# A change to a kernel

A Trainium2 kernel in raw Bass. Each change is traced through the code before it is run; then its result is given, and at the end why.

## The inputs

From the reference program:

~~~python
kernel_name = 'mk_early_fusion_d1_tok_img512_r4_a5b0e1'
~~~

The reference program's inputs, by name, type and shape:

~~~text
x: float32 [8, 32, 32, 29]
txt: float32 [8, 512, 128]
L0_tok_W: float32 [29, 128]
L0_attn_gamma: float32 [128]
L0_attn_beta: float32 [128]
L0_attn_Wq: float32 [128, 128]
L0_attn_bq: float32 [128]
L0_attn_Wk: float32 [128, 128]
L0_attn_bk: float32 [128]
L0_attn_Wv: float32 [128, 128]
L0_attn_bv: float32 [128]
L0_attn_Wpos: float32 [128, 128]
L0_attn_u_bias: float32 [8, 16]
L0_attn_v_bias: float32 [8, 16]
L0_attn_Wo: float32 [128, 128]
L0_attn_bo: float32 [128]
L0_ffn_Wr: float32 [128, 8]
L0_ffn_br: float32 [8]
L0_ffn_W1: float32 [8, 128, 512]
L0_ffn_W2: float32 [8, 128, 512]
L0_ffn_W3: float32 [8, 512, 128]
~~~

## The kernel

This version passes the check below. Parts that the changes do not touch are left out, as marked.

~~~python
from contextlib import ExitStack
import numpy as np
import concourse.bass as bass
from concourse import mybir
F32 = mybir.dt.float32
F16 = mybir.dt.float16
I32 = mybir.dt.int32
U32 = mybir.dt.uint32
ACT = mybir.ActivationFunctionType
ALU = mybir.AluOpType
AX = mybir.AxisListType
ds = bass.ds
P = 128
B = 8
S_IMG, S_TXT = 1024, 512
S = S_IMG + S_TXT
D = 128
NH, DH = 8, 16
UNITS = B * NH
F_IN = 29
NE = 8
HID = 512
CH = 512
NT = S // P
NC = S // CH
TC = CH // P
# ... lines 27 to 33 stand in the diff
QSCALE = float(1.0 / np.sqrt(np.float32(D)))
WSCALE = 64.0
# ... lines 36 to 42 stand in the diff
class Chain:
    def __init__(self, eng, sem, base=0):
        self.eng, self.sem, self.base, self.n = eng, sem, base, 0
    def add(self, ins):
        ins.then_inc(self.sem, 1)
        self.n += 1
    def settle(self):
        self.eng.wait_ge(self.sem, self.base + self.n)
    def settle_apart(self):
        self.settle()
        self.eng.sem_inc(self.sem, 1)
# ... lines 54 to 56 left out
def setup_block(nc, ctx, io, g):
    with ExitStack() as c:
        def sb(name, shape, dt=F32):
            return c.enter_context(nc.sbuf_tensor(name, shape, dt))
        def sem(name):
            return ctx.enter_context(nc.semaphore(name))
# ... lines 63 to 72 left out
        s_in, s_wt, s_rb, s_chain, s_wp, s_out, s_bd = (
            sem(n) for n in ("su_in", "su_wt", "su_rb", "su_chain", "su_wp", "su_out", "su_bd"))
        loads = [
# ... lines 76 to 82 left out
        with nc.Block() as block:
            @block.sync
            def _(sp):
# ... lines 86 to 88 left out
                for part, w in enumerate((wph, wpl, wph)):
                    rows = slice(part * DH, (part + 1) * DH)
                    sp.dma_start(io.WP3[0:NH, rows, :], w[:, :, :].rearrange("p a k -> p (a k)")).then_inc(s_out, 16)
                    sp.dma_start(io.WP3[NH, rows, :], w[0:DH, :, :].rearrange("p a k -> p (a k)")).then_inc(s_out, 16)
                sp.wait_ge(s_out, 16 * 6)
            @block.tensor
            def _(pe):
                pe.wait_ge(s_in, 16 * len(loads))
# ... lines 97 to 104 left out
            def _(dve):
                ch = Chain(dve, s_chain)
                dve.wait_ge(s_in, 16 * len(loads))
# ... lines 108 to 110 left out
                half = D // 2
# ... lines 112 to 120 left out
                dve.tensor_scalar(bd[:, :], hm[:, :], tmp[:, 2:3], None, ALU.mult).then_inc(s_bd, 1)
# ... lines 122 to 126 left out
def embed_block(nc, ctx, io, g):
    def kept(name, shape, dt=F32):
        return ctx.enter_context(nc.sbuf_tensor(name, shape, dt))
# ... lines 130 to 135 left out
    with ExitStack() as c:
        def sb(name, shape, dt=F32):
            return c.enter_context(nc.sbuf_tensor(name, shape, dt))
        def bank(name):
            return c.enter_context(nc.psum_tensor(name, [P, CH], F32))
        def sem(name):
            return ctx.enter_context(nc.semaphore(name))
# ... lines 143 to 167 left out
        s_out = [sem(f"em_out_stored{p}") for p in range(2)]
        links = 2 * (2 * NT + 3)
# ... lines 170 to 176 left out
        with nc.Block() as block:
            @block.sync
            def _(sp):
                def load(b):
                    sp.dma_start(x8[:, :, :], io.x[ds(b, 1)].rearrange("o a c f -> (o a c) f").rearrange(
                        "(t p) f -> p t f", p=P)).then_inc(s_x, 16)
                    sp.dma_start(h[:, 8:12, :], io.txt[ds(b, 1)].rearrange("o s d -> (o s) d").rearrange(
                        "(t p) d -> p t d", p=P)).then_inc(s_x, 16)
                def turn(b, p, nth, ahead, here):
# ... lines 186 to 193 left out
                    if here:
                        sp.wait_ge(s_lo, NC * (b + 2))
                        for t, parts in ((0, (hi[p], hi[p], lo[p])), (1, (hi[p], lo[p], hi[p]))):
                            dst = io.QK[ds(NH * b, NH), t, :, :]
                            for part, w in enumerate(parts):
                                sp.dma_start(dst[:, part * DH:(part + 1) * DH, :], w[:, t, :]).then_inc(s_out[p], 16)
                        sp.wait_ge(s_vs, NC * (b + 1) + 1)
                        sp.dma_start(io.VS[ds(NH * b, NH)].rearrange("h p n -> p h n"),
                                     vals[p][:, :, :, :].rearrange("p h t w -> p h (t w)")).then_inc(s_out[p], 16)
# ... lines 203 to 206 left out
                for p in range(2):
                    sp.sem_inc(s_out[p], 16 * 7)
                all_turns(sp, turn)
                for p in range(2):
                    sp.wait_ge(s_out[p], 16 * 7 * (B // 2 + 1))
            @block.gpsimd
            def _(pool):
# ... lines 214 to 229 left out
            def _(pe):
# ... lines 231 to 266 left out
            def _(act):
                act.sem_inc(s_full, 1)
                def turn(b, p, nth, ahead, here):
# ... lines 270 to 275 left out
                    if here:
                        for k in range(NC):
# ... lines 278 to 281 left out
                            act.activation(xn[:, cols], b_z[:, :], ACT.Identity, bias=g.beta[:, 0:1],
                                           scale=g.gamma[:, 0:1]).then_inc(s_xn, 1)
# ... lines 284 to 289 left out
                            for dst in (full, hi[p]):
                                act.activation(dst[:, 0, cols], b_q[:, :], ACT.Identity, bias=g.bqs[:, 0:1],
                                               scale=QSCALE)
# ... lines 293 to 296 left out
            def _(dve):
# ... lines 298 to 302 left out
                def turn(b, p, nth, ahead, here):
# ... lines 304 to 325 left out
                    dve.sem_inc(s_h0, 1)
                    for n, (src, dst) in enumerate(((h, z), (z, z2[1 - p]))):
# ... lines 328 to 343 left out
                        dve.sem_inc(s_z if n else s_hread, 1)
# ... lines 345 to 351 left out
    after = {"R": (5, 7, 9), "RC": (7, 9, 11), "X": (10, 12, 14, 16), "XC": (11, 13, 15, 17), "EV": (14, 26),
             "PV": (5, 9, 13, 17, 21, 25, 29), "NM": (32,), "GUARD": (34,)}
# ... lines 354 to 356 left out
        for _ in range(min(count, NT * NC - m)):
# ... lines 358 to 377 left out
LINKS_PREP = 2 * 4
def attend_block(nc, ctx, io, g):
    with ExitStack() as c:
        def sb(name, shape, dt=F32):
            return c.enter_context(nc.sbuf_tensor(name, shape, dt))
        def bank(name):
            return c.enter_context(nc.psum_tensor(name, [P, CH], F32))
        def sem(name):
            return ctx.enter_context(nc.semaphore("at_" + name))
        def pair(name, shape, dt=F32):
            return [sb(f"{name}{p}", shape, dt) for p in range(2)]
# ... lines 389 to 408 left out
        s_nm, s_guard, s_blank = sem("nm"), sem("guard"), sem("blank_rows")
        s_cxout, s_cxfree, s_apart = sem("cx_stored"), sem("cx_free"), sem("apart")
        s_sums, s_copied, s_cx, s_vchain, s_af, s_ah, s_dt, s_hi = (sem(n) for n in ("sums", "context_copied", "context", "vector_chain", "turned", "turned_hi", "diag", "diag_hi"))
        order = unit_order()
# ... lines 413 to 448 left out
        def turned(pe, k, p, use):
            pe.wait_ge(s_sread, use + 1)
# ... lines 451 to 454 left out
        def diagonal(pe, j, p, use):
            pe.wait_ge(s_sread, use + 1)
# ... lines 457 to 464 left out
        def premax(pe, m, p, v):
# ... lines 466 to 468 left out
            rows = slice(t * P, (t + 1) * P)
# ... lines 470 to 482 left out
            for i, (x, y, w, r, rows_out) in enumerate(pieces):
                ins = pe.matmul(out[0:rows_out, x - lo:y - lo], w, r, start=False, stop=(i == len(pieces) - 1))
            ins.then_inc(s_pre, 1)
        def turns(eng, body, batch_end):
            with eng.Fori(0, B) as b:
                with eng.Fori(0, NH // HEADS) as hp:
                    for n in range(HEADS):
                        p, head = n % 2, hp * HEADS + n
# ... lines 491 to 497 stand in the diff
            def _(sp):
                def load(q, v, head):
                    sp.dma_start(k3[q][0:PART, :], io.QK[ds(v, 1), 1].rearrange("o r s -> (o r) s")).then_inc(s_load[q], 16)
                    sp.dma_start(q3[q][0:PART, :], io.QK[ds(v, 1), 0].rearrange("o r s -> (o r) s")).then_inc(s_load[q], 16)
                    sp.dma_start(wp3[q][0:PART, :], io.WP3[ds(head, 1)].rearrange("o r s -> (o r) s")).then_inc(s_load[q], 16)
                    sp.dma_start(vo[q][:, :], io.VS[ds(v, 1)].rearrange("o r s -> (o r) s")).then_inc(s_load[q], 16)
                def guard(q, use):
                    sp.wait_ge(s_sread, use + SHARED + 1)
                    sp.dma_start(q3[q][GUARD_ROW:P, :], nmh[:, :]).then_inc(s_guard, 16)
                blank_rows = io.XS.rearrange("(u a r) d -> u a (r d)", u=UNITS, a=16)
                sp.wait_ge(s_clear, 2)
                load(0, 0, 0)
                sp.dma_start(io.QK[UNITS], io.QK[0]).then_inc(s_ahead, 16)
# ... lines 511 to 522 stand in the diff
            @block.tensor
            def _(pe):
                pe.sem_inc(s_pv, 2)
                pe.wait_ge(g.s_tables, 16 * 5)
                def step(kind, n, p, u, q, v, loads, use):
# ... lines 528 to 531 left out
                    elif kind == "R":
                        if n == 0:
                            pe.wait_ge(s_load[q], loads * 64)
                        turned(pe, n, q, use + n)
                    elif kind == "X":
                        if n < NC:
                            pe.wait_ge(s_a, v * NC + n + 1)
                        diagonal(pe, n, q, use + 3 + n)
                    elif kind == "PRE":
                        if n % 9 == 0:
                            pe.wait_ge(s_dg, v * 4 + n // 9 + 1)
                        premax(pe, n, q, v)
                    elif kind == "GUARD":
                        pe.wait_ge(s_nm, v + 1)
                        pe.wait_ge(s_sread, use + 8)
# ... lines 547 to 553 stand in the diff
                    pe.wait_ge(s_evac, (b + 1) * (NH * NC) + 1)
                    pe.wait_ge(s_sread, b * SHARED_B + SHARED * (NH + 1) + 1)
                    for k in range(NC):
                        for what in (1, 0):
                            if k:
# ... lines 559 to 567 left out
            def _(act):
                act.sem_inc(s_exp, 3)
                act.sem_inc(s_cxfree, 1)
                act.wait_ge(s_clear, 8)
                def leading(kind, n, q, v):
                    if kind == "RC":
                        act.wait_ge(s_af, v * NC + n + 1)
                        act.activation(ah[q][:, n * CH + 1:(n + 1) * CH + 1], af[:, n, :], ACT.Identity).then_inc(s_ah, 1)
                    elif kind == "XC":
                        act.wait_ge(s_dt, v * 4 + n + 1)
                        act.activation(dgh[q][:, 3 * n:3 * n + 3, :], dt[:, n, :].rearrange("p (t x) -> p t x", t=3),
# ... lines 579 to 585 stand in the diff
                            act.wait_ge(s_score, u * STEPS + n + 1)
                            if n % TC == 0:
                                act.wait_ge(s_pv, u * GROUPS + n // TC + 1)
                            act.activation(pt[:, (4 * ((GROUPS * p + n // TC) % 2)) + n % TC, :], score[n % 3][:, :],
                                           ACT.Exp).then_inc(s_exp, 1)
                def batch_end(b):
                    act.wait_ge(s_cxfree, b + 1)
                    for k in range(NC):
                        cols = slice(k * CH, (k + 1) * CH)
                        act.wait_ge(s_sums, b * NC + k + 1)
                        act.activation(sums[:, cols], shared[1][:, :], ACT.Identity).then_inc(s_copied, 1)
                        act.wait_ge(s_shared, b * SHARED_B + SHARED * (NH + 1) + k + 1)
                        act.activation(cx[:, cols], shared[0][:, :], ACT.Identity).then_inc(s_copied, 1)
                    act.wait_ge(s_copied, (b + 1) * (2 * NC))
                    act.sem_inc(s_sread, NC)
                turns(act, body, batch_end)
            @block.vector
            def _(dve):
# ... lines 604 to 614 left out
                dve.sem_inc(s_sread, 1)
                dve.sem_inc(s_max, 2)
                dve.sem_inc(s_evac, 1)
                dve.wait_ge(g.s_tables, 16 * 5)
                def step(ch, kind, n, p, u, q, v, use, head):
                    if kind == "R":
                        cols = slice(n * CH, (n + 1) * CH)
                        dve.wait_ge(s_shared, use + n + 1)
                        dve.scalar_tensor_tensor(ta[:, n, :], shared[0][:, :], g.rb[:, 0, head], rot[:, 0, cols],
                                                 ALU.add, ALU.mult)
                        dve.scalar_tensor_tensor(tb[:, n, :], shared[1][:, :], g.rb[:, 1, head], rot[:, 1, cols],
                                                 ALU.add, ALU.mult).then_inc(s_sread, 1)
                    elif kind == "X":
                        dve.wait_ge(s_shared, use + 3 + n + 1)
# ... lines 629 to 634 left out
                        dve.wait_ge(s_sread, use + 3 + n + 2)
                        dve.sem_inc(s_dt, 1)
# ... lines 637 to 643 left out
                    elif kind == "GUARD":
                        dve.wait_ge(s_shared, use + 8)
                        dve.tensor_copy(nmh[:, :], shared[0][0:NT, 0:P]).then_inc(s_sread, 1)
                    elif kind == "EV":
                        k = n
                        dve.wait_ge(s_pv, u * GROUPS + 3 * k + 3 + 2)
                        dve.tensor_copy(osb[:, ds(head[1], 1), k * CH:(k + 1) * CH].rearrange("p o s -> p (o s)"),
                                        o_bank[:, :]).then_inc(s_evac, 1)
                ch = Chain(dve, s_vchain)
# ... lines 653 to 659 stand in the diff
                        step(ch, kind, n, p, u, q, v, use, h)
                def batch_end(b):
                    for k in range(NC):
                        cols = slice(k * CH, (k + 1) * CH)
# ... lines 664 to 666 left out
                        dve.tensor_tensor(cx[:, cols], cx[:, cols], sums[:, cols], ALU.mult).then_inc(s_cx, 1)
                turns(dve, body, batch_end)
            @block.gpsimd
            def _(pool):
                def step(kind, n, q, v, use):
                    if kind == "R":
                        pool.wait_ge(s_sread, use + n + 2)
                        pool.tensor_tensor(af[:, n, :], ta[:, n, :], tb[:, n, :], ALU.add).then_inc(s_af, 1)
                    elif kind == "RC":
                        cols = slice(n * CH + 1, (n + 1) * CH + 1)
                        pool.wait_ge(s_ah, v * NC + n + 1)
                        pool.tensor_tensor(al[q][:, cols], af[:, n, :], ah[q][:, cols], ALU.subtract).then_inc(s_a, 1)
                    elif kind == "XC":
                        pool.wait_ge(s_hi, v * 4 + n + 1)
                        pool.tensor_tensor(dgl[q][:, 3 * n:3 * n + 3, :], dt[:, n, :].rearrange("p (t x) -> p t x", t=3),
                                           dgh[q][:, 3 * n:3 * n + 3, :], ALU.subtract).then_inc(s_dg, 1)
# ... lines 683 to 689 stand in the diff
                    pool.wait_ge(s_cx, (b + 1) * (2 * NC))
                    pool.sem_inc(s_apart, 1)
                    pool.dma_start(io.CT[ds(b, 1)].rearrange("o p s -> (o p) s"), cx[:, :]).then_inc(s_cxout, 16)
                    pool.wait_ge(s_cxout, 16 * (b + 1))
                    pool.sem_inc(s_cxfree, 1)
                turns(pool, body, batch_end)
                pool.wait_ge(s_apart, B)
def project_block(nc, ctx, io, g):
    with ExitStack() as c:
        def sb(name, shape, dt=F32):
            return c.enter_context(nc.sbuf_tensor(name, shape, dt))
        def bank(name):
            return c.enter_context(nc.psum_tensor(name, [P, CH], F32))
        def sem(name):
            return ctx.enter_context(nc.semaphore("pr_" + name))
# ... lines 705 to 714 left out
        s_const, s_o, s_hb, s_h1, s_var, s_std, s_xn, s_xt, s_xts, s_lg, s_lgr, s_chain = (
            sem(n) for n in ("const", "o_ready", "h_bias", "h1_done", "var", "std", "xn_done", "xt_ready",
                             "xt_copied", "logit_ready", "logit_read", "chain"))
        s_in, s_out = ([sem(f"{n}{k}") for k in range(NC)] for n in ("in", "stored"))
        links = 4
# ... lines 720 to 729 left out
        with nc.Block() as block:
            @block.sync
            def _(sp):
# ... lines 733 to 737 left out
                def load(b, k):
                    sp.dma_start(ct[k][:, :], contexts[ds(b, 1), k].rearrange("o p s -> (o p) s")).then_inc(s_in[k], 16)
                    sp.dma_start(h0[k][:, :, :], tokens[ds(b, 1), k].rearrange(
                        "o p t d -> (o p) t d")).then_inc(s_in[k], 16)
                def turn(r, k, nth, has):
                    if has(NC + 1) and has(1):
                        sp.wait_ge(s_h1, r + 2)
                        load(nth + 1 + (k == NC - 1), (k + 1) % NC)
                    if has(0):
                        sp.wait_ge(s_xn, r + 1)
                        sp.dma_start(io.H1[ds(r, 1)].rearrange("o p n -> (o p) n"),
                                     h1[k][:, :, :].rearrange("p t d -> p (t d)")).then_inc(s_out[k], 16)
                        sp.dma_start(io.XN[ds(r, 1)].rearrange("o p n -> (o p) n"),
                                     xn[k][:, :, :].rearrange("p t d -> p (t d)")).then_inc(s_out[k], 16)
                for k in range(NC):
                    sp.sem_inc(s_out[k], 32)
                    load(0, k)
                all_turns(sp, turn)
                for k in range(NC):
                    sp.wait_ge(s_out[k], 32 * (B + 1))
            @block.gpsimd
            def _(pool):
                pool.wait_ge(s_const, 48)
                with pool.Fori(0, B) as b:
                    for k in range(NC):
                        pool.wait_ge(s_in[k], 32 * (b + 1))
                        pool.tensor_tensor(h0[k][:, :, :], h0[k][:, :, :],
                                           bob[:, :].unsqueeze(1).to_broadcast([P, TC, D]), ALU.add).then_inc(s_hb, 1)
            @block.tensor
            def _(pe):
                pe.wait_ge(s_const, 48)
                def turn(r, k, nth, has):
                    before, ahead = (k - 1) % NC, (k + 2) % NC
                    if has(2):
                        pe.wait_ge(s_in[ahead], 32 * (nth + 1 + (k > 0)))
                        if has(-1):
                            pe.wait_ge(s_h1, r)
# ... lines 775 to 778 left out
                    if has(-1):
                        pe.wait_ge(s_xts, r)
# ... lines 781 to 785 left out
                    if has(0):
                        pe.wait_ge(s_xn, r + 1)
                        if has(-NC):
                            pe.wait_ge(s_xts, r - NC + 1)
                        for t in range(TC):
                            ins = pe.transpose(b_t[k][:, t * P:(t + 1) * P], xn[k][:, t, :], g.ident[:, :])
                        ins.then_inc(s_xt, 1)
                all_turns(pe, turn)
            @block.scalar
            def _(act):
                def turn(r, k, nth, has):
# ... lines 797 to 800 left out
                    if has(0):
                        act.wait_ge(s_xt, r + 1)
                        if has(-NC):
                            act.wait_ge(s_lg, r - NC + 1)
                        act.activation(xnt[k][:, :], b_t[k][:, :], ACT.Identity).then_inc(s_xts, 1)
                all_turns(act, turn)
            @block.vector
            def _(dve):
                dve.sem_inc(s_lgr, 1)
                dve.wait_ge(s_const, 48)
                def turn(r, k, nth, has):
# ... lines 812 to 816 left out
                    if has(1):
# ... lines 818 to 820 left out
                        dve.wait_ge(s_out[j], 32 * (nth + 1 + (k == NC - 1)))
                        dve.tensor_tensor(h1[j][:, :, :], b_o[j][:, :].rearrange("p (t d) -> p t d", t=TC),
                                          h0[j][:, :, :], ALU.add).then_inc(s_h1, 1)
                        dve.wait_ge(s_h1, r + 2)
# ... lines 825 to 832 left out
                    else:
                        dve.sem_inc(s_chain, 3)
# ... lines 835 to 842 left out
                    else:
                        dve.sem_inc(s_chain, 1)
# ... lines 845 to 853 left out
def route_block(nc, ctx, io, g):
    g.wh, g.wl = (ctx.enter_context(nc.sbuf_tensor(n, [P, 2, NE, HID], F16)) for n in ("w12_hi", "w12_lo"))
    g.w3 = ctx.enter_context(nc.sbuf_tensor("w3", [P, NE, TC, D], F32))
    g.s_w = ctx.enter_context(nc.semaphore("expert_weights"))
    with ExitStack() as c:
        def sb(name, shape, dt=F32):
            return c.enter_context(nc.sbuf_tensor(name, shape, dt))
        def sem(name):
            return ctx.enter_context(nc.semaphore("ro_" + name))
        w12 = sb("w12", [P, 2, NE, HID])
        s_w12, s_whi = sem("w12_in"), sem("w12_hi_done")
        rank, index, before = sb("rank", [P, NE]), sb("index", [P, SLOTS]), sb("before", [P, NE, NE])
        tri, ones, last = sb("tri", [P, P]), sb("ones", [P, P]), sb("last", [P, 1])
        l2, key, oh0, oh1 = (sb(n, [P, NG, NE]) for n in ("l2", "key", "oh0", "oh1"))
        sa, sbb = sb("scan_a", [P, NG, NE]), sb("scan_b", [P, NG, NE])
        v0, v1, r0, r1, gap, ex, den, s0, s1, e0, e1, imax, posf = (
            sb(n, [P, NG]) for n in ("v0", "v1", "r0", "r1", "gap", "ex", "den", "s0", "s1", "e0", "e1", "imax",
                                     "posf"))
        cnt = sb("cnt", [P, 2, NE])
        full = sb("fullm", [P, 2, NE])
# ... lines 874 to 880 stand in the diff
        token, meta = sb("token", [P, NG]), sb("meta", [P, NG, 2])
        rows, idx = [sb(f"rows{i}", [P, TC, ROW]) for i in range(RING)], [sb(f"idx{i}", [P, TC], I32) for i in range(RING)]
        bc, bp = (c.enter_context(nc.psum_tensor(n, [P, CH], F32)) for n in ("bc", "bp"))
        s_in, s_v, s_cnt, s_gap, s_ex, s_tp, s_pre, s_fix, s_fixed, s_pos = (
# ... lines 885 to 888 left out
        with nc.Block() as block:
            @block.sync
            def _(sp):
# ... lines 892 to 904 left out
                sp.dma_start(g.w3[:, :, :, :], io.W3.rearrange("e (c k) d -> k e c d", k=P)).then_inc(g.s_w, 16)
# ... lines 906 to 913 left out
            def _(act):
# ... lines 915 to 917 left out
                act.activation(g.wh[:, :, :, :], w12[:, :, :, :], ACT.Identity, scale=WSCALE).then_inc(s_whi, 1)
            @block.tensor
            def _(pe):
# ... lines 921 to 926 left out
                pe.matmul(bp[:, NE:2 * NE], ones[:, :], sa[:, NG - 1, :], start=True, stop=True).then_inc(s_pre, 1)
            @block.vector
            def _(dve):
                ch = Chain(dve, s_v)
                def do(ins):
                    ch.add(ins)
                    ch.settle()
# ... lines 934 to 985 left out
                while step < NG:
                    ch.add(dve.tensor_copy(dst[:, 0:step, :], src[:, 0:step, :]))
                    ch.add(dve.tensor_tensor(dst[:, step:NG, :], src[:, step:NG, :], src[:, 0:NG - step, :], ALU.add))
                    ch.settle()
                    src, dst, step = dst, (sa if dst is sbb else sbb), 2 * step
                assert src is sbb
                do(dve.tensor_copy(sa[:, :, :], sbb[:, :, :]))
# ... lines 993 to 1007 stand in the diff
                do(dve.tensor_reduce(posf[:, :], key[:, :, :], AX.X, ALU.add))
                do(dve.tensor_copy(g.pos[:, :], posf[:, :]))
                dve.sem_inc(s_pos, 1)
                do(dve.tensor_tensor(cmp_s[:, :, :], index[:, :].unsqueeze(2).to_broadcast([P, SLOTS, NE]),
                                     end[:, :].unsqueeze(1).to_broadcast([P, SLOTS, NE]), ALU.is_ge))
                do(dve.tensor_reduce(tef[:, :], cmp_s[:, :, :], AX.X, ALU.add))
                do(dve.tensor_scalar(tef[:, :], tef[:, :], float(NE - 1), None, ALU.min))
# ... lines 1015 to 1019 left out
            def _(pool):
                pool.wait_ge(s_pos, 1)
                with pool.Fori(0, NR // RING) as i:
                    for p in range(RING):
                        r = RING * i + p
                        pool.wait_ge(s_row[p], 32 * (i + 1))
                        pool.sem_inc(s_apart, 1)
                        pool.tensor_copy(idx[p][:, :], g.pos[:, ds(r * TC, TC)]).then_inc(s_idx, 1)
                        pool.tensor_copy(rows[p][:, :, 2 * D:ROW], meta[:, ds(r * TC, TC), :]).then_inc(s_idx, 1)
                        pool.wait_ge(s_idx, 2 * r + 2)
                        pool.sem_inc(s_apart, 1)
                        for t in range(TC):
                            pool.indirect_dma_start(io.XS, bass.IndirectOffsetOnAxis(idx[p][:, t:t + 1], 0),
                                                    rows[p][:, t, :], None).then_inc(s_sc[p], 16)
# ... lines 1034 to 1036 left out
def expert_block(nc, ctx, io, g):
    with ExitStack() as c:
        def sb(name, shape, dt=F32):
            return c.enter_context(nc.sbuf_tensor(name, shape, dt))
        def bank(name):
# ... lines 1042 to 1059 stand in the diff
        start = UNROLL
        loops = (SLOTS - start - UNROLL + 1) // UNROLL
        rest = start + UNROLL * loops
        def all_turns(eng, turn, experts=None):
            def several(s, count, turn_of):
# ... lines 1065 to 1071 left out
            several(1, start - 1, lambda n, e: fixed(1 + n, e))
            with eng.Fori(0, loops) as i:
                several(UNROLL * i + start, UNROLL, lambda n, e: turn(i, start + n, lambda k: True, e))
            several(rest, SLOTS - rest, lambda n, e: fixed(rest + n, e))
            fixed(SLOTS, experts(SLOTS - 1, 1) if experts else None)
# ... lines 1077 to 1086 stand in the diff
                    if has(UNROLL - 1):
                        if has(-1):
                            sp.wait_ge(s_place, s)
                        load(i, m + UNROLL - 1)
                for m in range(UNROLL - 2):
# ... lines 1092 to 1096 left out
                for b in range(B):
                    sp.dma_start(out[b * copies:(b + 1) * copies, :],
                                 io.OUT[b * copies:(b + 1) * copies, :]).then_inc(s_final, 16)
                sp.wait_ge(s_final, 16 * B + 1)
            @block.gpsimd
            def _(pool):
                def turn(i, m, has, e):
# ... lines 1104 to 1121 stand in the diff
                pe.wait_ge(g.s_w, 16)
# ... lines 1123 to 1151 stand in the diff
                    return [pe.snap(r, min_val=0, max_val=NE - 1) for r in registers[:count]]
                all_turns(pe, turn, experts)
            @block.scalar
            def _(act):
# ... lines 1156 to 1197 stand in the diff
    def dram(name, shape, dt=F32):
        return nc.dram_tensor(name, shape, dt, kind="Internal").ap()
    io.H0 = dram("h0_rows", (B, P, NT, D))
    io.QK = dram("qk_parts", (UNITS + 1, 2, PART, S), F16)
    io.VS = dram("v_rows", (UNITS + 1, P, NT * VW))
    io.WP3 = dram("wpos_parts", (NH + 1, PART, 2 * D), F16)
# ... lines 1204 to 1211 stand in the diff
        g = Names()
        g.ident, g.ident16 = sb("ident_sb", [P, P]), sb("ident16_sb", [P, P], F16)
        g.wt = sb("wt", [P, 4, D])
        g.bqs, g.bk, g.gamma, g.beta = (sb(n, [P, 1]) for n in ("bqs", "bk_sb", "gamma_sb", "beta_sb"))
        g.rb = sb("rb", [P, 2, NH + 1])
        g.lg = sb("logits", [P, NG, NE])
        g.pos = sb("pos", [P, NG], I32)
# ... lines 1219 to 1221 left out
def tables():
# ... lines 1223 to 1249 left out
    c = {
        "pe_tok": pe[:S_IMG],
        "tabs": np.stack(tabs),
        "rot": rot.astype(np.float32),
        "ident": np.eye(P, dtype=np.float32),
        "ident16": np.eye(P, dtype=np.float16),
        "mask1": np.repeat((row < col).astype(np.float32)[:, None], 3, 1),
        "mask2": np.repeat((row > col).astype(np.int32)[:, None], 3, 1),
# ... lines 1258 to 1265 stand in the diff
        "rank": np.broadcast_to(NE - np.arange(NE, dtype=np.float32), (P, NE)).copy(),
        "index": np.broadcast_to(np.arange(SLOTS, dtype=np.float32), (P, SLOTS)).copy(),
        "before": np.broadcast_to((np.arange(NE)[None, :] < np.arange(NE)[:, None]).astype(np.float32),
                                  (P, NE, NE)).copy(),
# ... lines 1270 to 1280 left out
    arrays, io = {}, Names()
# ... lines 1282 to 1285 left out
        vars(io)[name] = nc.dram_tensor(f"in_{name}", a.shape, mybir.dt.from_np(a.dtype), kind="ExternalInput").ap()
    io.out = nc.dram_tensor("out", (B, S, D), F32, kind="ExternalOutput").ap()
# ... lines 1288 to 1290 left out
~~~

## The check

Each version is built for the chip and then run in the instruction-level simulator with its race detector on. The run must end, and the outputs must be finite and agree with the reference within bounds. A version can fail by a data race, a semaphore race, a deadlock, NaN or inf, wrong values, a read of memory that it has not written, or a refusal by the build. The simulator fills memory that was never written with NaN and refuses most reads of bytes that still belong to an earlier tile. The race detector takes semaphore waits and drains, with what follows from them, as order. Queue order serves between TensorE's matmuls and transposes, except in the row-tile case below; on another engine it does not order a compute instruction's write after an earlier compute instruction's read, whatever the distance. It also counts as data races, when nothing orders them, two engines on one PSUM bank and 32-partition quadrant, reads included; two matmuls from different row tiles of one tiling mode into one bank and quadrant; and two Pool instructions in which different Q7 cores both read or both write the same 16 partitions, the cores being counted from each operand's start partition. A wait on an engine's compute instruction covers its earlier compute instructions. Most reads of SBUF or PSUM bytes last written under another tensor's name are refused, padding included.

## Change 1, to the kernel above

~~~diff
--- before.py
+++ after.py
@@ -27,7 +27,9 @@
 NG = B * NT
 NR = B * NC
 TOKENS = B * S
-SLOTS = NG + NE
+SW = 2
+WIDE = SW * P
+SLOTS = NG // SW + NE
 PART = 3 * DH
 GUARD_ROW = P - 1
 EPS = 1e-5
@@ -36,7 +38,7 @@
 HEADS = 4
 UNROLL = 8
 ROW = 2 * D + 2
-BLANK = SLOTS * P // UNITS
+BLANK = SLOTS * WIDE // UNITS
 RING = 4
 VW = 2 * DH
 DW = P + 1
@@ -491,7 +493,7 @@
                         u = b * NH + head
                         body(p=p, u=u, q=1 - p, v=u + 1, loads=b * (NH // 2) + hp * (HEADS // 2) + n // 2 + 1 + p,
                              use=b * SHARED_B + hp * (HEADS * SHARED) + SHARED * (n + 1), head=head,
-                             links=b * (NH * LINKS_PREP) + hp * (HEADS * LINKS_PREP) + LINKS_PREP * (n + 1))
+                             links=b * (NH * LINKS_PREP) + hp * (HEADS * LINKS_PREP) + LINKS_PREP * (n + 1), nth=n)
                 batch_end(b)
         with nc.Block() as block:
             @block.sync
@@ -511,12 +513,12 @@
                 sp.dma_start(io.VS[UNITS], io.VS[0]).then_inc(s_ahead, 16)
                 guard(0, 0)
                 sp.wait_ge(s_clear, 8)
-                def body(p, u, q, v, loads, use, head, links):
+                def body(p, u, q, v, loads, use, head, links, nth):
                     sp.wait_ge(s_pv, u * GROUPS + 2)
                     load(q, v, head + 1)
                     guard(q, use)
                     sp.dma_start(blank_rows[ds(u, 1)].rearrange("o a n -> (o a) n"),
-                                 io.blank[p].rearrange("(a r) d -> a (r d)", a=16)).then_inc(s_blank, 16)
+                                 io.blank[nth].rearrange("(a r) d -> a (r d)", a=16)).then_inc(s_blank, 16)
                 turns(sp, body, lambda b: sp.wait_ge(s_ahead, 32))
                 sp.wait_ge(s_guard, 16 * (UNITS + 1))
                 sp.wait_ge(s_blank, 16 * UNITS)
@@ -547,7 +549,7 @@
                         pe.transpose(shared[0][0:NT, 0:P], nm[:, :], g.ident[:, :]).then_inc(s_shared, 1)
                 for kind, n in PREPARE:
                     step(kind, n, None, None, 0, 0, 1, 0)
-                def body(p, u, q, v, loads, use, head, links):
+                def body(p, u, q, v, loads, use, head, links, nth):
                     for kind, n in order:
                         step(kind, n, p, u, q, v, loads, use)
                 def batch_end(b):
@@ -579,7 +581,7 @@
                                        ACT.Identity).then_inc(s_hi, 1)
                 for kind, n in PREPARE:
                     leading(kind, n, 0, 0)
-                def body(p, u, q, v, loads, use, head, links):
+                def body(p, u, q, v, loads, use, head, links, nth):
                     for kind, n in order:
                         leading(kind, n, q, v)
                         if kind == "S":
@@ -653,7 +655,7 @@
                 for kind, n in PREPARE:
                     step(ch, kind, n, None, None, 0, 0, 0, slice(0, 1))
                 assert ch.n == LINKS_PREP
-                def body(p, u, q, v, loads, use, head, links):
+                def body(p, u, q, v, loads, use, head, links, nth):
                     ch = Chain(dve, s_vchain, links)
                     for kind, n in order:
                         h = (None, head) if kind == "EV" else ds(head + 1, 1)
@@ -683,7 +685,7 @@
                 pool.wait_ge(s_clear, 8)
                 for kind, n in PREPARE:
                     step(kind, n, 0, 0, 0)
-                def body(p, u, q, v, loads, use, head, links):
+                def body(p, u, q, v, loads, use, head, links, nth):
                     for kind, n in order:
                         step(kind, n, q, v, use)
                 def batch_end(b):
@@ -874,7 +876,7 @@
         drop, kept = sb("drop", [P, 2]), sb("kept", [P, 2])
         dsel = sb("dsel", [P, 2, NE])
         tot, nt, start, end, base = (sb(n, [P, NE]) for n in ("tot", "ntile", "start", "end", "base"))
-        cmp_t, cmp_s, bsel = sb("cmp_t", [P, NE, NG]), sb("cmp_s", [P, SLOTS, NE]), sb("bsel", [P, NE, NE])
+        cmp_t, cmp_s, bsel = sb("cmp_t", [P, NE, NG // SW]), sb("cmp_s", [P, SLOTS, NE]), sb("bsel", [P, NE, NE])
         tef = sb("tef", [P, SLOTS])
         cxl = sb("cxl", [P, 2])
         h1l, xnl = sb("h1l", [P, D]), sb("xnl", [P, D])
@@ -993,15 +995,15 @@
                 dve.sem_inc(s_tp, 1)
                 dve.wait_ge(s_pre, 2)
                 do(dve.tensor_copy(tot[:, :], bp[:, NE:2 * NE]))
-                do(dve.tensor_scalar(posf[:, :], index[:, 0:NG], float(P), None, ALU.mult))
-                do(dve.tensor_tensor(cmp_t[:, :, :], tot[:, :].unsqueeze(2).to_broadcast([P, NE, NG]),
-                                     posf[:, :].unsqueeze(1).to_broadcast([P, NE, NG]), ALU.is_gt))
+                do(dve.tensor_scalar(posf[:, 0:NG // SW], index[:, 0:NG // SW], float(WIDE), None, ALU.mult))
+                do(dve.tensor_tensor(cmp_t[:, :, :], tot[:, :].unsqueeze(2).to_broadcast([P, NE, NG // SW]),
+                                     posf[:, 0:NG // SW].unsqueeze(1).to_broadcast([P, NE, NG // SW]), ALU.is_gt))
                 do(dve.tensor_reduce(nt[:, :], cmp_t[:, :, :], AX.X, ALU.add))
                 do(dve.tensor_tensor(bsel[:, :, :], before[:, :, :], nt[:, :].unsqueeze(1).to_broadcast([P, NE, NE]),
                                      ALU.mult))
                 do(dve.tensor_reduce(start[:, :], bsel[:, :, :], AX.X, ALU.add))
                 do(dve.tensor_tensor(end[:, :], start[:, :], nt[:, :], ALU.add))
-                do(dve.tensor_scalar(base[:, :], start[:, :], float(P), -1.0, ALU.mult, ALU.add))
+                do(dve.tensor_scalar(base[:, :], start[:, :], float(WIDE), -1.0, ALU.mult, ALU.add))
                 do(dve.tensor_tensor(base[:, :], bp[:, 0:NE], base[:, :], ALU.add))
                 do(dve.tensor_tensor(key[:, :, :], sa[:, :, :], over_g(base[:, :]), ALU.add))
                 do(dve.tensor_tensor(key[:, :, :], key[:, :, :], oh0[:, :, :], ALU.mult))
@@ -1042,18 +1044,19 @@
             return c.enter_context(nc.psum_tensor(name, [P, CH], F32))
         def sem(name):
             return ctx.enter_context(nc.semaphore("ex_" + name))
-        rows = [sb(f"ex_rows{i}", [P, ROW]) for i in range(UNROLL)]
-        xth, xtl = ([sb(f"ex_{n}{i}", [P, P], F16) for i in range(2)] for n in ("xth", "xtl"))
-        h1s, pr, gl = ([sb(f"ex_{n}{i}", [P, HID]) for i in range(2)] for n in ("h1s", "pr", "gl"))
-        y = [sb(f"ex_y{i}", [P, D]) for i in range(2)]
-        place = [sb(f"ex_place{i}", [P, 1], I32) for i in range(2)]
-        b_x, b_y = bank("b_x"), bank("b_y")
+        rows = [sb(f"ex_rows{i}", [P, SW, ROW]) for i in range(UNROLL)]
+        xth, xtl = ([sb(f"ex_{n}{i}", [P, WIDE], F16) for i in range(2)] for n in ("xth", "xtl"))
+        h1s, pr = ([sb(f"ex_{n}{i}", [P, CH]) for i in range(2)] for n in ("h1s", "pr"))
+        gl = [[sb(f"ex_gl{i}_{j}", [P, CH]) for j in range(2)] for i in range(2)]
+        y = [sb(f"ex_y{i}", [P, SW, D]) for i in range(2)]
+        place = [sb(f"ex_place{i}", [P, SW], I32) for i in range(2)]
+        b_x, b_y = bank("b_x"), [bank(f"b_y{i}") for i in range(2)]
         b1, b2 = ([bank(f"{n}{i}") for i in range(2)] for n in ("b1_", "b2_"))
         s_xt, s_xth, s_xts, s_h, s_h1, s_pr, s_gl, s_y, s_ys, s_place, s_apart, s_final = (
             sem(n) for n in ("xt_ready", "xt_hi", "xt_lo", "h_ready", "h1_copied", "product", "gelu", "y_ready",
                              "y_done", "place", "apart", "final"))
         s_x, s_out = [sem(f"rows{i}_in") for i in range(UNROLL)], [sem("y0_stored"), sem("y1_stored")]
-        def half(i, m):
+        def pair(i, m):
             return m % 2, UNROLL // 2 * i + m // 2
         def quarter(i, m):
             return m % UNROLL, i + m // UNROLL
@@ -1077,10 +1080,10 @@
         with nc.Block() as block:
             @block.sync
             def _(sp):
-                xs = io.XS.rearrange("(s p) d -> s p d", p=P)
+                xs = io.XS.rearrange("(s t p) d -> s p t d", t=SW, p=P)
                 def load(i, m):
                     n, _ = quarter(i, m)
-                    sp.dma_start(rows[n][:, :], xs[ds(UNROLL * i + m, 1)].rearrange("o p d -> (o p) d")).then_inc(
+                    sp.dma_start(rows[n][:, :, :], xs[ds(UNROLL * i + m, 1)].rearrange("o p t d -> (o p) t d")).then_inc(
                         s_x[n], 16)
                 def turn(i, m, has, e):
                     s = UNROLL * i + m
@@ -1104,18 +1107,19 @@
                     s = UNROLL * i + m
                     if has(-1):
                         n, _ = quarter(i, m - 1)
-                        p, _ = half(i, m - 1)
-                        pool.wait_ge(s_ys, s + 1)
+                        p, _ = pair(i, m - 1)
+                        pool.wait_ge(s_ys, s + 2)
                         pool.sem_inc(s_apart, 1)
-                        pool.tensor_copy(place[p][:, :], rows[n][:, 2 * D + 1:ROW]).then_inc(s_place, 1)
+                        pool.tensor_copy(place[p][:, :], rows[n][:, :, 2 * D + 1]).then_inc(s_place, 1)
                         pool.wait_ge(s_place, s)
                         pool.sem_inc(s_apart, 1)
-                        pool.indirect_dma_start(io.OUT, bass.IndirectOffsetOnAxis(place[p][:, 0:1], 0),
-                                                y[p][:, :], None).then_inc(s_out[p], 16)
+                        for t in range(SW):
+                            pool.indirect_dma_start(io.OUT, bass.IndirectOffsetOnAxis(place[p][:, t:t + 1], 0),
+                                                    y[p][:, t, :], None).then_inc(s_out[p], 16)
                 all_turns(pool, turn)
                 pool.wait_ge(s_apart, 2 * SLOTS)
                 for p in range(2):
-                    pool.wait_ge(s_out[p], 16 * (SLOTS // 2))
+                    pool.wait_ge(s_out[p], 16 * SW * (SLOTS // 2))
                 pool.sem_inc(s_final, 1)
             @block.tensor
             def _(pe):
@@ -1123,29 +1127,40 @@
                 def turn(i, m, has, e):
                     s = UNROLL * i + m
                     p = m % 2
-                    if has(1):
-                        n, before = quarter(i, m + 1)
-                        pe.wait_ge(s_x[n], 16 * (before + 1))
-                        pe.wait_ge(s_xts, s + 2)
-                        pe.transpose(b_x[:, 0:P], rows[n][:, 0:D], g.ident[:, :]).then_inc(s_xt, 1)
-                    if has(0):
-                        pe.wait_ge(s_xts, s + 2)
-                        pe.wait_ge(s_pr, s + 1)
-                        for j, out in enumerate((b1[p], b2[p])):
-                            for q in range(TC):
-                                for n, (w, x) in enumerate(((g.wh, xth), (g.wh, xtl), (g.wl, xth))):
-                                    ins = pe.matmul(out[:, q * P:(q + 1) * P],
-                                                    w[:, j, ds(e[1], 1), q * P:(q + 1) * P].rearrange("p o h -> p (o h)"),
-                                                    x[p][:, :], start=(n == 0), stop=(n == 2))
-                        ins.then_inc(s_h, 1)
-                    if has(-1):
-                        pe.wait_ge(s_gl, s)
-                        pe.wait_ge(s_ys, s)
-                        for q in range(TC):
-                            ins = pe.matmul(b_y[:, 0:D], gl[1 - p][:, q * P:(q + 1) * P],
-                                            g.w3[:, ds(e[0], 1), q, :].rearrange("p o d -> p (o d)"), start=(q == 0),
-                                            stop=(q == TC - 1))
-                        ins.then_inc(s_y, 1)
+                    for half in range(2):
+                        if has(0):
+                            if half == 0:
+                                pe.wait_ge(s_xts, s + 2)
+                            pe.wait_ge(s_pr, 2 * s + half + 1)
+                            for j, out in enumerate((b1[half], b2[half])):
+                                for c in range(2):
+                                    q = 2 * half + c
+                                    for n, (w, x) in enumerate(((g.wh, xth), (g.wh, xtl), (g.wl, xth))):
+                                        ins = pe.matmul(
+                                            out[:, c * WIDE:(c + 1) * WIDE],
+                                            w[:, j, ds(e[1], 1), q * P:(q + 1) * P].rearrange("p o h -> p (o h)"),
+                                            x[p][:, :], start=(n == 0), stop=(n == 2))
+                            ins.then_inc(s_h, 1)
+                        if has(1) and half == 0:
+                            n, before = quarter(i, m + 1)
+                            pe.wait_ge(s_x[n], 16 * (before + 1))
+                            pe.wait_ge(s_xts, s + 2)
+                            for t in range(SW):
+                                ins = pe.transpose(b_x[:, t * P:(t + 1) * P], rows[n][:, t, 0:D], g.ident[:, :])
+                            ins.then_inc(s_xt, 1)
+                        if has(-1):
+                            pe.wait_ge(s_gl, 2 * s - 1 + half)
+                            if half == 0:
+                                pe.wait_ge(s_ys, s)
+                            for c in range(2):
+                                q = 2 * half + c
+                                for t in range(SW):
+                                    ins = pe.matmul(b_y[1 - p][:, t * D:(t + 1) * D],
+                                                    gl[1 - p][half][:, c * WIDE + t * P:c * WIDE + (t + 1) * P],
+                                                    g.w3[:, ds(e[0], 1), q, :].rearrange("p o d -> p (o d)"),
+                                                    start=(q == 0 and t == 0), stop=(q == TC - 1 and t == SW - 1))
+                            if half == 1:
+                                ins.then_inc(s_y, 1)
                 registers = [pe.alloc_register(f"expert{n}") for n in range(2 * UNROLL + 1)]
                 def experts(s, count):
                     pe.load(registers[:count], g.te[0:1, ds(s, count)])
@@ -1156,42 +1171,54 @@
                 def turn(i, m, has, e):
                     s = UNROLL * i + m
                     p = m % 2
+                    if has(0):
+                        act.wait_ge(s_h, 2 * s + 1)
+                        act.activation(h1s[0][:, :], b1[0][:, :], ACT.Identity, scale=WSCALE ** -2).then_inc(s_h1, 1)
                     if has(1):
                         act.wait_ge(s_xt, s + 2)
-                        if has(-1):
-                            act.wait_ge(s_h, s)
-                        act.activation(xth[1 - p][:, :], b_x[:, 0:P], ACT.Identity).then_inc(s_xth, 1)
-                    if has(-1):
-                        act.wait_ge(s_pr, s + 2)
-                        act.activation(gl[1 - p][:, :], pr[1 - p][:, :], ACT.Gelu).then_inc(s_gl, 1)
+                        act.activation(xth[1 - p][:, :], b_x[:, 0:WIDE], ACT.Identity).then_inc(s_xth, 1)
                     if has(0):
-                        act.wait_ge(s_h, s + 1)
-                        act.activation(h1s[p][:, :], b1[p][:, :], ACT.Identity,
-                                       scale=WSCALE ** -2).then_inc(s_h1, 1)
+                        act.wait_ge(s_pr, 2 * s + 3)
+                        if has(-2):
+                            act.wait_ge(s_y, s - 1)
+                        act.activation(gl[p][0][:, :], pr[0][:, :], ACT.Gelu).then_inc(s_gl, 1)
+                        act.wait_ge(s_h, 2 * s + 2)
+                        act.activation(h1s[1][:, :], b1[1][:, :], ACT.Identity, scale=WSCALE ** -2).then_inc(s_h1, 1)
+                        act.wait_ge(s_pr, 2 * s + 4)
+                        act.activation(gl[p][1][:, :], pr[1][:, :], ACT.Gelu).then_inc(s_gl, 1)
                 all_turns(act, turn)
             @block.vector
             def _(dve):
                 dve.sem_inc(s_pr, 2)
-                dve.sem_inc(s_ys, 1)
+                dve.sem_inc(s_ys, 2)
                 dve.sem_inc(s_xts, 1)
                 def turn(i, m, has, e):
                     s = UNROLL * i + m
                     p = m % 2
+                    def product(half):
+                        dve.wait_ge(s_h1, 2 * s + half + 1)
+                        if has(-1):
+                            dve.wait_ge(s_gl, 2 * s - 1 + half)
+                        dve.tensor_tensor(pr[half][:, :], b2[half][:, :], h1s[half][:, :], ALU.mult).then_inc(s_pr, 1)
+                    if has(0):
+                        product(0)
                     if has(1):
                         dve.wait_ge(s_xth, s + 2)
-                        dve.tensor_tensor(xtl[1 - p][:, :], b_x[:, 0:P], xth[1 - p][:, :],
+                        dve.tensor_tensor(xtl[1 - p][:, :], b_x[:, 0:WIDE], xth[1 - p][:, :],
                                           ALU.subtract).then_inc(s_xts, 1)
                     if has(0):
-                        dve.wait_ge(s_h1, s + 1)
-                        dve.tensor_tensor(pr[p][:, :], b2[p][:, :], h1s[p][:, :], ALU.mult).then_inc(s_pr, 1)
+                        product(1)
                     if has(-1):
                         n, _ = quarter(i, m - 1)
-                        _, before = half(i, m - 1)
+                        _, before = pair(i, m - 1)
                         dve.wait_ge(s_y, s)
                         if m > 2:
-                            dve.wait_ge(s_out[1 - p], 16 * before)
-                        dve.scalar_tensor_tensor(y[1 - p][:, :], b_y[:, 0:D], rows[n][:, 2 * D:2 * D + 1],
-                                                 rows[n][:, D:2 * D], ALU.mult, ALU.add).then_inc(s_ys, 1)
+                            dve.wait_ge(s_out[1 - p], 16 * SW * before)
+                        for t in range(SW):
+                            ins = dve.scalar_tensor_tensor(y[1 - p][:, t, :], b_y[1 - p][:, t * D:(t + 1) * D],
+                                                           rows[n][:, t, 2 * D:2 * D + 1], rows[n][:, t, D:2 * D],
+                                                           ALU.mult, ALU.add)
+                        ins.then_inc(s_ys, 1)
                 all_turns(dve, turn)
 STAGES = (setup_block, embed_block, attend_block, project_block, route_block, expert_block)
 def program(nc, io):
@@ -1204,8 +1231,8 @@
     io.CT = dram("context", (B, P, S))
     io.H1 = dram("residual", (NR, P, TC * D))
     io.XN = dram("normed_rows", (NR, P, TC * D))
-    io.XS = dram("routed_rows", (SLOTS * P, ROW))
-    io.OUT = dram("final_rows", (TOKENS + 2 * BLANK, D))
+    io.XS = dram("routed_rows", (SLOTS * WIDE, ROW))
+    io.OUT = dram("final_rows", (TOKENS + HEADS * BLANK, D))
     with ExitStack() as ctx:
         def sb(name, shape, dt=F32):
             return ctx.enter_context(nc.sbuf_tensor(name, shape, dt))
@@ -1258,8 +1285,9 @@
         "head_mask": heads,
         "pick": pick,
         "token": (np.arange(NG)[None, :] * P + row).astype(np.float32),
-        "blank": np.concatenate([np.zeros((2 * BLANK, ROW - 1), np.float32),
-                                 (TOKENS + np.arange(2 * BLANK, dtype=np.float32))[:, None]], 1).reshape(2, BLANK, ROW),
+        "blank": np.concatenate([np.zeros((HEADS * BLANK, ROW - 1), np.float32),
+                                 (TOKENS + np.arange(HEADS * BLANK, dtype=np.float32))[:, None]],
+                                1).reshape(HEADS, BLANK, ROW),
         "last": last,
         "tri": (row < np.arange(P)[None, :]).astype(np.float32),
         "ones": np.ones((P, P), np.float32),
~~~

### Trace

1. The hunks, in order.
- Constants: `SW = 2`, `WIDE = 256`, `SLOTS = NG // SW + NE`, `BLANK = SLOTS * WIDE // UNITS`.
- Attend: every `body` gains `nth`, and the blank DMA reads `io.blank[nth]`.
- Route: `cmp_t` shrinks, and `posf`, `nt`, `base` use 256-row tiles.
- Expert tiles: `rows` [P,2,258], `xth/xtl` [P,256], `h1s/pr` per half, `gl` per parity and half, `y` and `place` two wide, `b_y` two banks; `half` becomes `pair`.
- Expert sync, gpsimd, tensor, scalar and vector: new loads, two scatters per slot, and counts per half on `s_h`, `s_h1`, `s_pr`, `s_gl`.
- Program and tables: sizes of `XS`, `OUT` and `blank`.

2. Constants. NG = 96, so SLOTS = 48 + 8 = 56. `loops = (56-8-8+1)//8 = 5`, `rest = 48`, and 8 turns are left before `fixed(SLOTS)`. The last loop trip has i = 4, m = 15, which is slot 47. Its load is slot 54, and turn 48 loads 55. All lie below 56.

3. Blank rows. BLANK = 56*256/64 = 224, and 224/16 = 14 rows per `a`. XS has 14336 = 64*224 rows. Source and destination are both [16, 14*258]. `nth=n` runs 0..3, `blank` has HEADS = 4 planes, and all five `body` signatures take the name. Since u = 8b + 4hp + n, XS row r holds destination TOKENS + (r mod 896), and OUT has TOKENS + 896 rows. This fits.

4. Routing. XS has 14336 rows for 12288 tokens plus up to 8*256 of rounding. `nt` counts j in 0..47 with tot > 256j; tot = 12288 gives 48. The sum of `nt` is at most 48 + 8 = 56. `base` uses start*256 - 1, in step with the slots. `posf` is written in columns 0:48 before `cmp_t` reads those columns, and later wholly overwritten by the reduce. `index` has 56 columns, so 0:48 is inside. The copy into `g.te` is left out and cannot be checked.

5. Memory. PSUM holds b_x, two b_y, two b1, two b2: 7 banks of 8. The rows tiles grow from 8256 to 16512 bytes and the other growth is a few KiB, beside about 48 KiB of expert weights; no limit is near.

6. Does PE overwrite b1/b2 too early? `s_pr` starts at 2, and slot s half h brings it to 2s+h+3. PE waits `2 * s + half + 1`, which is the product of slot s-1, same half. For s = 0 it needs 1 and 2, met by the seed. That product itself waited `s_h1`, so ACT's read of b1 is over too. Closed, with no two engines in one bank.

7. Accumulation flags. In b1/b2, group c = 0 ends before c = 1 starts in the bank; the Trainium skill's PSUM page says `first_mm` clears bits but not data, so columns 0:256 survive. In b_y, only (q 0, t 0) has start. The matmul (q 0, t 1) writes columns 128:256, whose bits that start has cleared, so it overwrites. For q = 1..3 both column sets accumulate. Half 1 comes after other banks' matmuls, which do not touch these bits. Sums are right.

8. Are xth/xtl overwritten while slot s-1 uses them? The old `s_h` wait before xth is gone. ACT now waits `s_h >= 2s+1` and `s_xt >= s+2`; the transpose sits in PE turn s, after all matmuls of slot s-1 in turn s-1. A wait on it covers those. xtl follows `s_xth`, so DVE inherits the order. At turn -1, slot 0's transpose waits `s_xts >= 1`, seeded. Closed. b_x is read by ACT, then DVE after `s_xth`; PE rewrites after `s_xts >= s+2`, the xtl of slot s.

9. h1s and pr are now single per half. ACT writes h1s[0] for slot s after `s_h >= 2s+1`; PE issued that after `s_pr >= 2s+1`, the product of slot s-1 half 0. Half 1 is the same with 2s+2. DVE writes pr[half] after `s_gl >= 2s-1+half`: gl counts from 0, so slot s-1 half h is 2(s-1)+h+1 = 2s-1+h. ACT's gelu waits 2s+3 and 2s+4, the two products of slot s. All closed.

10. gl[p][half] is reused every two slots. ACT waits `s_y >= s-1` where `has(-2)`; slot s-2 makes `s_y` s-1, on the half-1 matmul, covering both halves. PE reads after `s_gl >= 2s-1+half`. At s = 5: slot 4 gives 9 and 10, and the waits are 9 and 10.

11. b_y and y. `s_ys` is seeded 2; slot s-1 brings it to s+2. PE at turn s writes b_y[1-p], last used by slot s-3, whose read brings `s_ys` to s, the value waited. DVE's two instructions read after `s_y >= s`, and the increment is on the second, covering the first. y[1-p] waits `16 * SW * before`: for slot 2, before = 1, so 32, both scatters of slot 0. `m > 2` skips only slots 0 and 1.

12. Pool. `place` is copied after `s_ys >= s+2`, which follows DVE's wait on the scatters of slot s-3, so the old offsets are free. The strided source [P,2] matches the [P,2] int32 destination, both SBUF. Pool waits its own `s_place` before scattering. SP reloads rows of slot s-1 after `s_place >= s`, which follows the y reads. Final counts: 32*28 = 896 per parity, and `s_apart` 2*56.

13. Could two scatters in flight name one dummy row? The period is 896 rows, 3.5 slots, so slot 3's second half repeats slot 0's first half. y of slot 2 waits for the scatters of slot 0, and slot 3's scatter follows in DVE and Pool order. Slots s and s+1 span 512 rows, which are distinct. Within one DMA the 128 rows are unique, as the DMA page requires. Closed.

14. Deadlock? Turn s: PE h0 needs xtl(s) from turn s-1; the transpose then needs only older events; y half 0 needs gl(s-1,0), done in ACT turn s-1; h1 needs pr(s-1,1). ACT: h1s[0], xth(s+1), gl0, h1s[1], gl1; DVE: product 0, xtl, product 1, y. Product 0 needs ACT's first step; gl0 needs product 0; product 1 needs h1s[1], which needs PE h1. PE h1 waits on nothing of ACT turn s. y(s-1) needs PE half 1, which needs gl(s-1,1). No cycle. Turn 56 has only `has(-1)` work: gl waits 111 and 112, and 112 is 2*56.

15. Correctness of the layout: xs gives rows[p, t]; transposes fill columns t*128; pr puts hidden chunk c at c*256 + token; gl slices c*WIDE + t*P; y[:, t] pairs with rows[:, t]. Consistent. Any use of the old name `half()` in left-out lines cannot be seen; every printed use is renamed.

16. The riskiest access is the single pr/h1s pair per half shared by successive slots, closed by `dve.wait_ge(s_gl, 2 * s - 1 + half)` and PE's `s_pr` wait; next is b_y with one start, closed by the cleared bits. No fault was found, so the forecast is that the version passes.

Verdict before the run: it passes the check (chance of passing: 86 in 100).

### Result

The version passed the check. It also gave the right result on a Trainium2 chip.

## Why change 1 passed

A near version failed with a data race:

~~~text
RaceCondition: Single-core race (core 0)
WRITE(final_rows) without proper synchronization with prior op WRITE(final_rows) that updates ex_y1_stored to 816, but this WRITE only waited on ex_y1_stored >= 800. Both are SDMA packets (numbered per (queue, engine) ring, over the whole run, in the order their producers registered them): prior is packet #211 on SWDGE queue 0 (qPoolDynamic) engine 0; current is packet #214 on SWDGE queue 0 (qPoolDynamic) engine 8: different SDMA engines of one queue, and nothing but a waited semaphore orders packets across engines. Remedy: wait the earlier DMA's semaphore before issuing the later one, or keep [cut]
[cut]
~~~

From that version to this one (the hunks that bear on the fault; 4 others are left out):

~~~diff
--- before.py
+++ after.py
@@ -494,5 +494,5 @@
                         body(p=p, u=u, q=1 - p, v=u + 1, loads=b * (NH // 2) + hp * (HEADS // 2) + n // 2 + 1 + p,
                              use=b * SHARED_B + hp * (HEADS * SHARED) + SHARED * (n + 1), head=head,
-                             links=b * (NH * LINKS_PREP) + hp * (HEADS * LINKS_PREP) + LINKS_PREP * (n + 1))
+                             links=b * (NH * LINKS_PREP) + hp * (HEADS * LINKS_PREP) + LINKS_PREP * (n + 1), nth=n)
                 batch_end(b)
         with nc.Block() as block:
@@ -514,10 +514,10 @@
                 guard(0, 0)
                 sp.wait_ge(s_clear, 8)
-                def body(p, u, q, v, loads, use, head, links):
+                def body(p, u, q, v, loads, use, head, links, nth):
                     sp.wait_ge(s_pv, u * GROUPS + 2)
                     load(q, v, head + 1)
                     guard(q, use)
                     sp.dma_start(blank_rows[ds(u, 1)].rearrange("o a n -> (o a) n"),
-                                 io.blank[p].rearrange("(a r) d -> a (r d)", a=16)).then_inc(s_blank, 16)
+                                 io.blank[nth].rearrange("(a r) d -> a (r d)", a=16)).then_inc(s_blank, 16)
                 turns(sp, body, lambda b: sp.wait_ge(s_ahead, 32))
                 sp.wait_ge(s_guard, 16 * (UNITS + 1))
@@ -1233,5 +1233,5 @@
     io.XN = dram("normed_rows", (NR, P, TC * D))
     io.XS = dram("routed_rows", (SLOTS * WIDE, ROW))
-    io.OUT = dram("final_rows", (TOKENS + 2 * BLANK, D))
+    io.OUT = dram("final_rows", (TOKENS + HEADS * BLANK, D))
     with ExitStack() as ctx:
         def sb(name, shape, dt=F32):
@@ -1286,6 +1286,7 @@
         "pick": pick,
         "token": (np.arange(NG)[None, :] * P + row).astype(np.float32),
-        "blank": np.concatenate([np.zeros((2 * BLANK, ROW - 1), np.float32),
-                                 (TOKENS + np.arange(2 * BLANK, dtype=np.float32))[:, None]], 1).reshape(2, BLANK, ROW),
+        "blank": np.concatenate([np.zeros((HEADS * BLANK, ROW - 1), np.float32),
+                                 (TOKENS + np.arange(HEADS * BLANK, dtype=np.float32))[:, None]],
+                                1).reshape(HEADS, BLANK, ROW),
         "last": last,
         "tri": (row < np.arange(P)[None, :]).astype(np.float32),
~~~

The riskiest place is the dummy rows of `io.OUT`. Unused routed rows carry a destination from `blank`, repeating every HEADS * BLANK = 896 rows, or 3.5 slots of 256. A first-half scatter of slot s shares rows with the second half of slot s+3, and a second-half one with the first half of slot s+4. `dve.wait_ge(s_out[1 - p], 16 * SW * before)` orders both: y of slot s+2 waits for both scatters of slot s, and Pool scatters s+3 only after `s_ys`.

The near version had two planes, 448 rows, 1.75 slots, so neighbouring slots shared rows. In its message 816 = 16 × 51, the first scatter of slot 51. The wait of 800 = 16 × 50 covers odd slots up to 49. The message does not name the current slot; likely it is the second scatter of slot 52. Slot 51's first half takes dummy rows 64 to 191 and slot 52's second half 0 to 127, so 64 to 127 collide if both are blank.

`io.blank[nth]`, with the four-plane `blank` table and the larger `OUT`, removes that. The rule, that nothing but a waited semaphore orders two DMAs' packets across different SDMA engines, comes from the message and the Trainium skill's DMA page.

The trace in hindsight. The forecast was right. Step 13 decided it: period 896, 3.5 slots, reuse ordered by the wait of slot s+2's y on slot s's scatters. It is the hazard the near version met. The recounted numbers hold: `s_pr` 2s+h+3, `s_ys` s+2, `s_gl` 111 and 112, final counts 896 and 112. Step 4 left the `te` lines open and step 15 the left-out uses of `half()`. The pass settles that the build and the simulated result do not break on them, and the chip run gave the right result too. The near version was not run on a chip as far as the text shows.

To carry over. When a change enlarges the tile that scatters padding rows to dummy destinations, divide the dummy period by the new tile size and check that any two scatters sharing a row have a semaphore wait between them.
